# A change to a kernel

A Trainium2 kernel in raw Bass for eight cores. Each change is traced through the code before it is run; then its result is given, and at the end why.

## The inputs

The reference program's inputs, by name, type and shape, before any split over the cores:

~~~text
x: float32 [4, 128, 64, 160]
L0_conv_w1: float32 [128, 128]
L0_conv_b1: float32 [128]
L0_conv_g1: float32 [128]
L0_conv_be1: float32 [128]
L0_conv_m1: float32 [128]
L0_conv_v1: float32 [128]
L0_conv_off_w: float32 [27, 256, 3, 3]
L0_conv_off_b: float32 [27]
L0_conv_dcn_w: float32 [128, 128, 3, 3]
L0_conv_dcn_b: float32 [128]
L0_conv_g2: float32 [128]
L0_conv_be2: float32 [128]
L0_conv_m2: float32 [128]
L0_conv_v2: float32 [128]
L1_conv_kernel_td: float32 [128, 1, 9, 128]
L1_conv_kernel_dt: float32 [128, 1, 9, 128]
L1_conv_kernel_lr: float32 [128, 1, 9, 128]
L1_conv_kernel_rl: float32 [128, 1, 9, 128]
~~~

## The kernel

This version passes the check below.

~~~python
from contextlib import ExitStack
import numpy as np
import concourse.bass as bass
from concourse import mybir
F32 = mybir.dt.float32
I32 = mybir.dt.int32
U32 = mybir.dt.uint32
ALU = mybir.AluOpType
ACT = mybir.ActivationFunctionType
B, C, H, W = 4, 128, 64, 160
P = 128
CORES = 8
CORE_OF_IMAGE = (0, 2, 4, 6)
WP = W + 2
PADDED = (H + 2) * WP + 2
TAPS = 9
CORNERS = 4
PATCH = CORNERS * C
TABLE_W = W + 2
TABLE_ROWS = (H + 2) * TABLE_W
TR, TC = 4, 32
BLOCKS, JT = H // TR, W // TC
TILES = BLOCKS * JT
OFFS = 3 * TAPS
KX = 3
STRIDE = 32
SLOTS = 4
GROUP_TAPS = 3
PAIRED_TAPS = 6
FLIPS = 3
FLIP_ROWS = TR + 2
SP = 4
SW = W + 2 * SP
COL = H + 2 * SP
V_STEPS, H_STEPS = H - 1, W - 1
CUT_FIRST, CUT_STEPS = 100, 11
EPS = 1e-5
STATS = H // 2
N_CONST = 2 * P + JT * 2 * TAPS + OFFS
assert TR * TC == P and C == P and JT * TAPS <= P
def shape_constants():
    c = np.zeros((P, N_CONST), np.float32)
    c[:, 0:P] = np.eye(P, dtype=np.float32)
    c[:, P:2 * P] = np.kron(np.eye(C // 4), np.full((4, 4), 0.25))
    p, tap = np.arange(P), np.arange(TAPS)
    at = np.zeros((P, JT, 2, TAPS), np.float32)
    at[:, :, 0, :] = (p // TC)[:, None, None] + (tap // 3 - 1)
    at[:, :, 1, :] = (p % TC)[:, None, None] + (np.arange(JT) * TC)[None, :, None] + (tap % 3 - 1)
    c[:, 2 * P:N_CONST - OFFS] = at.reshape(P, -1)
    for kx in range(KX):
        c[kx * STRIDE:kx * STRIDE + OFFS, N_CONST - OFFS:] = np.eye(OFFS, dtype=np.float32)
    return c
def feat_units(b):
    return range(0, 3) if b == 0 else range(2 * b + 1, min(2 * b + 3, H // 2))
def first_fill(b):
    return sum(len(feat_units(k)) + 2 for k in range(b))
def build(nc, x, xflip, table, consts, params, w1t, offw, offb, dcnw, sweepw, out):
    with ExitStack() as ctx:
        def sb(name, shape, dt=F32):
            return ctx.enter_context(nc.sbuf_tensor(name, shape, dt))
        def sem(name):
            return ctx.enter_context(nc.semaphore(name))
        cst = sb("cst", [P, N_CONST])
        ident, avg4 = cst[:, 0:P], cst[:, P:2 * P]
        pixel_yx = cst[:, 2 * P:N_CONST - OFFS].rearrange("p (j n) -> p j n", j=JT)
        sum_kx = cst[0:KX * STRIDE, N_CONST - OFFS:]
        prm = sb("prm", [P, 10])
        w1_sb = sb("w1_sb", [P, C])
        w1r = sb("w1r", [P, C])
        offw_sb = sb("offw_sb", [P, 6, KX * STRIDE])
        offb_sb = sb("offb_sb", [P, OFFS])
        dcn_sb = sb("dcn_sb", [P, TAPS, C])
        mean_w = sb("mean_w", [P, JT, C])
        bn = sb("bn", [P, 8])
        inv1, inv2, c1, c2 = (bn[:, k:k + 1] for k in (2, 3, 4, 5))
        c1n = sb("c1n", [P, 1])
        ones = sb("ones", [P, P])
        inv2_diag = sb("inv2_diag", [P, P])
        stat = sb("stat", [P, STATS, 6])
        mv = sb("mv", [P, 2])
        dev = sb("dev", [P, 4])
        norm = sb("norm", [P, 2, 2])
        img = sb("img", [P, H, W])
        flip = sb("flip", [P, FLIPS, FLIP_ROWS * WP])
        featx = sb("featx", [P, PADDED])
        out_cols = featx[:, 0:W * H].rearrange("p (w h) -> p w h", h=H)
        ysb = sb("ysb", [P, JT, TR, TC])
        base = sb("base", [P, JT, OFFS])
        off = sb("off", [P, JT, OFFS])
        fl_i = sb("fl_i", [P, JT, 2 * TAPS], I32)
        gt = sb("gt", [P, JT, 2 * TAPS])
        fl = sb("fl", [P, JT, 2 * TAPS])
        frac = sb("frac", [P, JT, 2 * TAPS])
        row_no = sb("row_no", [P, JT, TAPS])
        mask = sb("mask", [P, JT, TAPS])
        wa = sb("wa", [P, JT, TAPS])
        wb = sb("wb", [P, JT, TAPS])
        low = sb("low", [P, JT, 2 * TAPS])
        idx = sb("idx", [P, 2, JT, TAPS], U32)
        wts = sb("wts", [P, 2, JT, TAPS, CORNERS])
        inside = sb("inside", [P, P])
        inside_t = sb("inside_t", [P, 2, P])
        corners = sb("corners", [P, SLOTS, TAPS, PATCH])
        all_corners = corners[:].rearrange("p s k n -> p (s k n)")
        sweep_w = all_corners[:, 0:TAPS * PATCH].rearrange("p (s k o) -> p s k o", s=4, o=C)
        state = all_corners[:, TAPS * PATCH:TAPS * PATCH + H * SW].rearrange("p (h w) -> p h w", w=SW)
        samp = sb("samp", [P, 3, GROUP_TAPS * P])
        dcn_mean = samp[:].rearrange("p u n -> p (u n)")[:, 0:JT * P].rearrange("p (j n) -> p j n", j=JT)
        pre = sb("pre", [P, 2, TR, TC])
        col = sb("col", [P, 2, COL])
        def bank(name):
            return ctx.enter_context(nc.psum_tensor(name, [P, 512], F32))
        turned = [bank(f"turned{u}") for u in range(3)]
        pacc = [bank(f"pacc{u}") for u in range(2)]
        pconv = [bank(f"pconv{u}") for u in range(2)]
        poff = bank("poff")
        psmall, pinside = pacc[1], poff[:, 2 * P:3 * P]
        const_in = sem("const_in")
        w1_in = sem("w1_in")
        offw_in = sem("offw_in")
        dcn_in = sem("dcn_in")
        sweep_w_in = [sem(f"sweep_w_in{s}") for s in range(4)]
        x_in = [sem(f"x_in{b}") for b in range(BLOCKS)]
        flip_in = [sem(f"flip_in{b}") for b in range(BLOCKS)]
        zeroed = sem("zeroed")
        bn_step = sem("bn_step")
        bn_root = sem("bn_root")
        stats_done = sem("stats_done")
        gn_step = sem("gn_step")
        avg_mm = sem("avg_mm")
        gn_root = sem("gn_root")
        norm_ready = sem("norm_ready")
        w1_scaled = sem("w1_scaled")
        c1_mm = sem("c1_mm")
        c1_ready = sem("c1_ready")
        dcn_scaled = sem("dcn_scaled")
        mean_mm = sem("mean_mm")
        mean_kept = sem("mean_kept")
        mean_turned = sem("mean_turned")
        mean_ready = sem("mean_ready")
        flip_ready = sem("flip_ready")
        conv_mm = sem("conv_mm")
        conv_kept = sem("conv_kept")
        off_mm = sem("off_mm")
        calc = sem("calc")
        off_ready = sem("off_ready")
        mask_ready = sem("mask_ready")
        idx_ready = sem("idx_ready")
        wts_ready = sem("wts_ready")
        inside_ready = sem("inside_ready")
        inside_mm = sem("inside_mm")
        inside_kept = sem("inside_kept")
        fetched = [[sem(f"fetched{s}_{u}") for u in range(3)] for s in range(SLOTS)]
        scaled = sem("scaled")
        blended = sem("blended")
        turn_mm = sem("turn_mm")
        samp_ready = sem("samp_ready")
        acc_mm = sem("acc_mm")
        acc_done = sem("acc_done")
        pre_ready = sem("pre_ready")
        inv2_ready = sem("inv2_ready")
        mid_ready = sem("mid_ready")
        pads_zero = sem("pads_zero")
        state_norm = sem("state_norm")
        row_mm = sem("row_mm")
        row_ready = sem("row_ready")
        col_mm = sem("col_mm")
        col_ready = sem("col_ready")
        col_kept = sem("col_kept")
        out_ready = sem("out_ready")
        out_saved = sem("out_saved")
        LEVELS = CORNERS - 1
        def tile_at(t):
            return divmod(t, JT)
        def pixels(image, t):
            b, j = tile_at(t)
            return image[:, b * TR:(b + 1) * TR, j * TC:(j + 1) * TC]
        def padded_rows(a, r0, r1):
            return a[:, r0 * WP:r1 * WP].rearrange("p (r w) -> p r w", w=WP)[:, :, 1:1 + W]
        def feat_bank(b, n):
            return turned[n] if b == 0 else pconv[n % 2]
        cuts = [*range(W, 16, -16), 16, 4, 0]
        stores = [(lo, hi) for hi, lo in zip(cuts, cuts[1:])]
        def row_of(sweep, t):
            return t + 1 if sweep == 0 else H - 2 - t
        def row_part(n, part):
            cut = CUT_FIRST - SP * (n % CUT_STEPS)
            return (0, cut) if part == 0 else (cut, W)
        def parts_needed(n, part):
            return 2 * n if part or n % CUT_STEPS == 0 else 2 * n - 1
        def col_of(sweep, t):
            return t + 1 if sweep == 2 else W - 2 - t
        norm_rows = [(0, 2), (2, 4), *((r, r + 4) for r in range(4, H, 4))]
        norm_waits = {1: 1, 2: 2, 4: 3, 8: len(norm_rows)}
        block = ctx.enter_context(nc.Block())
        @block.sync
        def _(sp):
            for b in range(BLOCKS):
                sp.dma_start(img[:, b * TR:(b + 1) * TR, :], x[:, b * TR:(b + 1) * TR, :]).then_inc(x_in[b], 16)
                if b == 0:
                    sp.dma_start(cst[:], consts).then_inc(const_in, 16)
                    sp.dma_start(prm[:], params).then_inc(const_in, 16)
                    sp.dma_start(offb_sb[:], offb.partition_broadcast(P)).then_inc(const_in, 16)
            sp.dma_start(w1_sb[:], w1t).then_inc(w1_in, 16)
            for b in range(BLOCKS):
                if b >= FLIPS:
                    sp.wait_ge(conv_mm, first_fill(b - FLIPS + 1))
                sp.dma_start(flip[:, b % FLIPS, :], xflip[:, b * TR * WP:(b * TR + FLIP_ROWS) * WP]).then_inc(flip_in[b], 16)
                if b == 0:
                    sp.dma_start(offw_sb[:], offw).then_inc(offw_in, 16)
                if b == 1:
                    sp.dma_start(dcn_sb[:], dcnw).then_inc(dcn_in, 16)
            sp.wait_ge(turn_mm, TILES - SLOTS + 1)
            for s in range(4):
                sp.dma_start(sweep_w[:, s], sweepw[:, s]).then_inc(sweep_w_in[s], 16)
            for n, (lo, hi) in enumerate(stores):
                sp.wait_ge(out_ready, W - lo)
                sp.dma_start(out[:, lo:hi, :], out_cols[:, lo:hi, :]).then_inc(out_saved, 16)
            sp.wait_ge(out_saved, 16 * len(stores))
        @block.gpsimd
        def _(pool):
            pool.memset(featx[:], 0.0).then_inc(zeroed, 1)
            for t in range(TILES):
                b, j = tile_at(t)
                s = t % SLOTS
                if j == 0:
                    pool.wait_ge(idx_ready, b + 1)
                if t >= SLOTS:
                    pool.wait_ge(turn_mm, t - SLOTS + 1)
                for k in range(TAPS):
                    u = k // GROUP_TAPS
                    pool.indirect_dma_start(
                        out=corners[:, s, k, :], out_offset=None, in_=table,
                        in_offset=bass.IndirectOffsetOnAxis(ap=idx[:, b % 2, j, k:k + 1], axis=0)).then_inc(fetched[s][u], 16)
            pool.wait_ge(turn_mm, TILES)
            pool.memset(state[:, :, 0:SP], 0.0).then_inc(pads_zero, 1)
            pool.memset(state[:, :, SP + W:SW], 0.0).then_inc(pads_zero, 1)
            pool.wait_ge(mid_ready, TILES)
            for n in range(W):
                w = W - 1 - n
                pool.wait_ge(col_ready, H_STEPS + 1 + n)
                pool.tensor_tensor(out_cols[:, w, :], img[:, :, w], col[:, (H_STEPS + n) % 2, SP:SP + H], ALU.add).then_inc(out_ready, 1)
        @block.tensor
        def _(pe):
            def group_average(n):
                for k in range(2):
                    pe.wait_ge(gn_step, 5 * n + 1 + 2 * k)
                    src = mv[:, 0:1] if k == 0 else dev[:, 1:2]
                    pe.matmul(psmall[:, k:k + 1], avg4, src, start=True, stop=True).then_inc(avg_mm, 1)
            def feats(b):
                n = first_fill(b)
                for i, unit in enumerate(feat_units(b)):
                    if b:
                        pe.wait_ge(conv_kept, n + i - 1)
                    pe.matmul(feat_bank(b, n + i)[:, 0:2 * W], w1r[:], img[:, 2 * unit:2 * unit + 2, :].rearrange("p r w -> p (r w)"),
                              start=True, stop=True).then_inc(conv_mm, 1)
            def offset_half(b, i, sources=(0, 1)):
                n = first_fill(b) + len(feat_units(b)) + i
                if 0 in sources:
                    pe.wait_ge(flip_ready, b + 1)
                if 1 in sources:
                    pe.wait_ge(conv_kept, n - i)
                for k in range(6):
                    if k // 3 in sources:
                        at = (2 * i + k % 3) * WP
                        if k < 3:
                            rows = flip[:, b % FLIPS, at:at + 2 * WP]
                        else:
                            rows = featx[:, b * TR * WP + at:b * TR * WP + at + 2 * WP]
                        mm = pe.matmul(pconv[n % 2][0:KX * STRIDE, 0:2 * WP], offw_sb[:, k, :], rows,
                                       start=(k == 0), stop=(k == 5))
                if 1 in sources:
                    mm.then_inc(conv_mm, 1)
            def keep_clock_up(n):
                for _ in range(n):
                    pe.matmul(poff[:, 0:2 * P], ident, cst[:, 0:2 * P], start=True, stop=True)
            def offsets(b):
                pe.wait_ge(conv_kept, first_fill(b + 1))
                if b:
                    pe.wait_ge(inside_kept, b)
                for j in range(JT):
                    mm = pe.matmul(poff[:, j * OFFS:(j + 1) * OFFS], ysb[0:KX * STRIDE, j].rearrange("p r c -> p (r c)"),
                                   sum_kx, start=True, stop=True)
                mm.then_inc(off_mm, 1)
            def turn_inside(b):
                pe.wait_ge(inside_ready, b + 1)
                pe.transpose(pinside, inside[:], ident).then_inc(inside_mm, 1)
            def turn(t):
                pe.wait_ge(blended, LEVELS * (t + 1))
                if t:
                    pe.wait_ge(samp_ready, t)
                else:
                    pe.wait_ge(mean_ready, 2)
                for k in range(TAPS):
                    u, i = divmod(k, GROUP_TAPS)
                    mm = pe.transpose(turned[u][:, i * P:(i + 1) * P], corners[:, t % SLOTS, k, 0:C], ident)
                mm.then_inc(turn_mm, 1)
            def product(t):
                b, j = tile_at(t)
                acc = pacc[t % 2][:, 0:P]
                if t >= 2:
                    pe.wait_ge(pre_ready, t - 1)
                if j == 0:
                    pe.wait_ge(inside_kept, b + 1)
                pe.matmul(acc, mean_w[:, j, :], inside_t[:, b % 2, :], start=True, stop=False)
                pe.matmul(acc, ident, padded_rows(featx, b * TR + 1, b * TR + 1 + TR)[:, :, j * TC:(j + 1) * TC],
                          start=False, stop=False)
                pe.wait_ge(samp_ready, t + 1)
                for k in range(TAPS):
                    u, i = divmod(k, GROUP_TAPS)
                    mm = pe.matmul(acc, dcn_sb[:, k, :], samp[:, u, i * P:(i + 1) * P], start=False, stop=(k == TAPS - 1))
                mm.then_inc(acc_mm, 1)
            pe.wait_ge(const_in, 48)
            pe.wait_ge(x_in[BLOCKS - 8], 16)
            keep_clock_up(10)
            group_average(0)
            pe.wait_ge(norm_ready, 1)
            pe.wait_ge(w1_in, 16)
            pe.matmul(psmall[:, 2:3], w1_sb[:], norm[:, 0, 1:2], start=True, stop=True).then_inc(c1_mm, 1)
            pe.wait_ge(w1_scaled, 1)
            feats(0)
            pe.wait_ge(offw_in, 16)
            for source in range(2):
                for i in range(2):
                    offset_half(0, i, (source,))
            offsets(0)
            pe.wait_ge(inv2_ready, 1)
            pe.matmul(psmall[:, P:2 * P], ones[:], inv2_diag[:], start=True, stop=True)
            pe.wait_ge(dcn_in, 16)
            for k in range(TAPS):
                mm = pe.matmul(psmall[:, 4 + k:5 + k], dcn_sb[:, k, :], norm[:, 0, 1:2], start=True, stop=True)
            mm.then_inc(mean_mm, 1)
            pe.wait_ge(mean_kept, 1 + JT)
            for j in range(JT):
                mm = pe.transpose(turned[j // 4][:, (j % 4) * P:(j % 4 + 1) * P], dcn_mean[:, j, :], ident)
            mm.then_inc(mean_turned, 1)
            turn_inside(0)
            feats(1)
            offset_half(1, 0)
            offset_half(1, 1)
            pe.wait_ge(dcn_scaled, 1)
            for t in range(TILES + 1):
                b, j = tile_at(t)
                if t >= 1:
                    product(t - 1)
                if b + 1 < BLOCKS and b and j == 0:
                    offset_half(b + 1, 1)
                if t < TILES:
                    turn(t)
                if b + 1 < BLOCKS:
                    if j == 0:
                        offsets(b + 1)
                    if j == 2:
                        turn_inside(b + 1)
                if b + 2 < BLOCKS:
                    if j == JT - 2:
                        feats(b + 2)
                    if j == JT - 1:
                        offset_half(b + 2, 0)
            keep_clock_up(4)
            group_average(1)
            keep_clock_up(2)
            pe.wait_ge(pads_zero, 2)
            pe.wait_ge(state_norm, 1)
            for sweep in range(2):
                pe.wait_ge(sweep_w_in[sweep], 16)
                for t in range(V_STEPS):
                    n = sweep * V_STEPS + t
                    prev = row_of(sweep, t - 1)
                    for part in range(2):
                        lo, hi = row_part(n, part)
                        if n:
                            pe.wait_ge(row_ready, parts_needed(n, part))
                        for k in range(TAPS):
                            for half in (slice(0, C // 2), slice(C // 2, C)):
                                mm = pe.matmul(turned[part][half, 0:hi - lo], sweep_w[:, sweep, k, half],
                                               state[:, prev, lo + k:hi + k], start=(k == 0), stop=(k == TAPS - 1))
                        mm.then_inc(row_mm, 1)
            for sweep in range(2, 4):
                pe.wait_ge(sweep_w_in[sweep], 16)
                for t in range(H_STEPS):
                    n = (sweep - 2) * H_STEPS + t
                    pe.wait_ge(col_ready, n + 1)
                    for k in range(TAPS):
                        for half in (slice(0, C // 2), slice(C // 2, C)):
                            mm = pe.matmul(turned[n % 2][half, 0:H], sweep_w[:, sweep, k, half], col[:, n % 2, k:k + H],
                                           start=(k == 0), stop=(k == TAPS - 1))
                    mm.then_inc(col_mm, 1)
                    pe.matmul(pacc[0][0:C // 2, 0:P], ident[:, 0:C // 2], ident, start=True, stop=True)
        @block.scalar
        def _(act):
            def root(n):
                act.wait_ge(gn_step, 5 * n + 4)
                act.activation(dev[:, 3:4], dev[:, 2:3], ACT.Sqrt).then_inc(gn_root, 1)
            def normalize_flip(b):
                rows = padded_rows(flip[:, b % FLIPS], 1 if b == 0 else 0, FLIP_ROWS - (1 if b == BLOCKS - 1 else 0))
                act.wait_ge(flip_in[b], 16)
                act.activation(rows, rows, ACT.Identity, bias=norm[:, 0, 1:2], scale=norm[:, 0, 0:1]).then_inc(flip_ready, 1)
            def keep_feats(b):
                n = first_fill(b)
                for i, unit in enumerate(feat_units(b)):
                    act.wait_ge(conv_mm, n + i + 1)
                    act.activation(padded_rows(featx, 2 * unit + 1, 2 * unit + 3),
                                   feat_bank(b, n + i)[:, 0:2 * W].rearrange("p (r w) -> p r w", w=W),
                                   ACT.Identity, bias=c1n[:], scale=inv1).then_inc(conv_kept, 1)
            def keep_half(b, i):
                n = first_fill(b) + len(feat_units(b)) + i
                if b:
                    act.wait_ge(off_mm, b)
                act.wait_ge(conv_mm, n + 1)
                for kx in range(KX):
                    part = slice(kx * STRIDE, (kx + 1) * STRIDE)
                    rows = pconv[n % 2][part, 0:2 * WP].rearrange("p (r w) -> p r w", w=WP)[:, :, kx:kx + W]
                    op = act.copy(ysb[part, :, 2 * i:2 * i + 2, :].rearrange("p j r c -> p r j c"),
                                  rows.rearrange("p r (j c) -> p r j c", c=TC))
                op.then_inc(conv_kept, 1)
            def masks(b):
                act.wait_ge(off_ready, b + 1)
                if b:
                    act.wait_ge(inside_ready, b)
                act.activation(mask[:], off[:, :, 2 * TAPS:OFFS], ACT.Sigmoid).then_inc(mask_ready, 1)
            def keep_inside(b):
                act.wait_ge(inside_mm, b + 1)
                act.copy(inside_t[:, b % 2, :], pinside).then_inc(inside_kept, 1)
            def scale_corner(t, u):
                b, j = tile_at(t)
                s = t % SLOTS
                if j == 0 and u == 0:
                    act.wait_ge(wts_ready, b + 1)
                act.wait_ge(fetched[s][u], 16 * GROUP_TAPS * (t // SLOTS + 1))
                for k in range(GROUP_TAPS * u, GROUP_TAPS * (u + 1)):
                    for c in range(2 if k < PAIRED_TAPS else 1):
                        corner = corners[:, s, k, c * C:(c + 1) * C]
                        op = act.activation(corner, corner, ACT.Copy, scale=wts[:, b % 2, j, k, c:c + 1])
                if u == 2:
                    op.then_inc(scaled, 1)
            def keep_samples(t):
                act.wait_ge(turn_mm, t + 1)
                if t:
                    act.wait_ge(acc_mm, t)
                for u in range(3):
                    op = act.copy(samp[:, u], turned[u][:, 0:GROUP_TAPS * P])
                op.then_inc(samp_ready, 1)
            def batch_norm(t):
                act.wait_ge(acc_mm, t + 1)
                if t >= 2:
                    act.wait_ge(mid_ready, t - 1)
                act.activation(pre[:, t % 2].rearrange("p r w -> p (r w)"), pacc[t % 2][:, 0:P], ACT.Relu, bias=c2).then_inc(pre_ready, 1)
            act.wait_ge(bn_step, 1)
            act.activation(bn[:, 6:8], bn[:, 0:2], ACT.Sqrt).then_inc(bn_root, 1)
            root(0)
            act.wait_ge(norm_ready, 1)
            act.wait_ge(zeroed, 2)
            normalize_flip(0)
            act.wait_ge(c1_ready, 1)
            keep_feats(0)
            keep_half(0, 0)
            keep_half(0, 1)
            masks(0)
            act.wait_ge(mean_turned, 1)
            for u in range(2):
                n = min(4, JT - 4 * u)
                act.copy(mean_w[:, 4 * u:4 * u + n, :].rearrange("p j o -> p (j o)"), turned[u][:, 0:n * P]).then_inc(mean_ready, 1)
            keep_inside(0)
            normalize_flip(1)
            keep_feats(1)
            keep_half(1, 0)
            keep_half(1, 1)
            for t in range(TILES + 3):
                b, j = tile_at(t)
                if t < TILES:
                    scale_corner(t, 0)
                if 2 <= t < TILES + 2:
                    keep_samples(t - 2)
                if b and b + 1 < BLOCKS:
                    if j == 0:
                        keep_feats(b + 1)
                    if j == 1:
                        keep_half(b + 1, 0)
                if b + 1 < BLOCKS and j == JT - 1:
                    keep_inside(b + 1)
                if t < TILES:
                    scale_corner(t, 1)
                if t >= 3:
                    batch_norm(t - 3)
                if t < TILES:
                    scale_corner(t, 2)
                if b and b + 1 < BLOCKS and j == 1:
                    keep_half(b + 1, 1)
                if b + 1 < BLOCKS and j == 2:
                    masks(b + 1)
                if b + 2 < BLOCKS and j == JT - 2:
                    normalize_flip(b + 2)
            root(1)
            act.wait_ge(norm_ready, 2)
            for r0, r1 in norm_rows:
                act.activation(state[:, r0:r1, SP:SP + W], img[:, r0:r1, :], ACT.Identity,
                               bias=norm[:, 1, 1:2], scale=norm[:, 1, 0:1]).then_inc(state_norm, 1)
            for t in range(H_STEPS):
                act.wait_ge(col_ready, t + 2)
                act.copy(state[:, :, SP + col_of(2, t)], col[:, (t + 1) % 2, SP:SP + H]).then_inc(col_kept, 1)
        @block.vector
        def _(dve):
            def group_norm(n):
                s0 = 5 * n
                dve.wait_ge(stats_done, BLOCKS * (n + 1))
                dve.bn_aggr(mv[:], stat[:].rearrange("p n s -> p (n s)")).then_inc(gn_step, 1)
                dve.wait_ge(gn_step, s0 + 1)
                dve.wait_ge(avg_mm, 2 * n + 1)
                dve.tensor_tensor(dev[:, 0:1], mv[:, 0:1], psmall[:, 0:1], ALU.subtract).then_inc(gn_step, 1)
                dve.wait_ge(gn_step, s0 + 2)
                dve.scalar_tensor_tensor(out=dev[:, 1:2], in0=dev[:, 0:1], scalar=dev[:, 0:1], in1=mv[:, 1:2],
                                         op0=ALU.mult, op1=ALU.add).then_inc(gn_step, 1)
                dve.wait_ge(avg_mm, 2 * n + 2)
                dve.tensor_scalar(dev[:, 2:3], psmall[:, 1:2], EPS, None, ALU.add).then_inc(gn_step, 1)
                dve.wait_ge(gn_root, n + 1)
                dve.reciprocal(norm[:, n, 0:1], dev[:, 3:4]).then_inc(gn_step, 1)
                dve.wait_ge(gn_step, s0 + 5)
                dve.scalar_tensor_tensor(out=norm[:, n, 1:2], in0=psmall[:, 0:1], scalar=-1.0, in1=norm[:, n, 0:1],
                                         op0=ALU.mult, op1=ALU.mult).then_inc(norm_ready, 1)
            links = [0]
            def link(op):
                links[0] += 1
                op.then_inc(calc, 1)
                dve.wait_ge(calc, links[0])
            ys, xs = slice(0, TAPS), slice(TAPS, 2 * TAPS)
            def row_numbers(b):
                y0 = float(b * TR)
                dve.wait_ge(off_mm, b + 1)
                link(dve.tensor_tensor(off[:], poff[:, 0:JT * OFFS].rearrange("p (j n) -> p j n", j=JT), base[:], ALU.add))
                dve.tensor_scalar(off[:, :, ys], off[:, :, ys], -1.0 - y0, H - y0, ALU.max, ALU.min)
                dve.tensor_scalar(off[:, :, xs], off[:, :, xs], -1.0, float(W), ALU.max, ALU.min).then_inc(off_ready, 1)
            def row_floors(b):
                dve.wait_ge(off_ready, b + 1)
                at = off[:, :, 0:2 * TAPS]
                link(dve.tensor_copy(fl_i[:], at))
                link(dve.tensor_copy(fl[:], fl_i[:]))
                link(dve.tensor_tensor(gt[:], fl[:], at, ALU.is_gt))
                link(dve.tensor_tensor(fl[:], fl[:], gt[:], ALU.subtract))
                dve.tensor_tensor(frac[:], at, fl[:], ALU.subtract)
                link(dve.scalar_tensor_tensor(out=row_no[:], in0=fl[:, :, ys], scalar=float(TABLE_W), in1=fl[:, :, xs],
                                              op0=ALU.mult, op1=ALU.add))
                dve.tensor_scalar(idx[:, b % 2], row_no[:], float((b * TR + 1) * TABLE_W + 1), None, ALU.add).then_inc(idx_ready, 1)
            def patch_weights(b):
                dve.wait_ge(mask_ready, b + 1)
                w = wts[:, b % 2]
                fy, fx = frac[:, :, ys], frac[:, :, xs]
                link(dve.tensor_tensor(wa[:], fx, mask[:], ALU.mult))
                link(dve.tensor_tensor(wb[:], mask[:], wa[:], ALU.subtract))
                dve.tensor_tensor(w[:, :, :, 3], fy, wa[:], ALU.mult)
                link(dve.tensor_tensor(w[:, :, :, 1], fy, wb[:], ALU.mult))
                dve.tensor_tensor(w[:, :, :, 2], wa[:], w[:, :, :, 3], ALU.subtract)
                dve.tensor_tensor(w[:, :, :, 0], wb[:], w[:, :, :, 1], ALU.subtract).then_inc(wts_ready, 1)
            def inside_weights(b):
                y0 = float(b * TR)
                if b:
                    dve.wait_ge(inside_mm, b)
                dve.tensor_scalar(low[:, :, ys], off[:, :, ys], -1.0, H - y0, ALU.mult, ALU.add)
                link(dve.tensor_scalar(low[:, :, xs], off[:, :, xs], -1.0, float(W), ALU.mult, ALU.add))
                dve.scalar_tensor_tensor(out=gt[:, :, ys], in0=off[:, :, ys], scalar=1.0 + y0, in1=low[:, :, ys], op0=ALU.add, op1=ALU.min)
                link(dve.scalar_tensor_tensor(out=gt[:, :, xs], in0=off[:, :, xs], scalar=1.0, in1=low[:, :, xs], op0=ALU.add, op1=ALU.min))
                link(dve.scalar_tensor_tensor(out=low[:, :, ys], in0=gt[:, :, ys], scalar=1.0, in1=mask[:], op0=ALU.min, op1=ALU.mult))
                dve.scalar_tensor_tensor(out=inside[:, 0:JT * TAPS].rearrange("p (j k) -> p j k", j=JT), in0=gt[:, :, xs], scalar=1.0,
                                         in1=low[:, :, ys], op0=ALU.min, op1=ALU.mult).then_inc(inside_ready, 1)
            def add_corner(t, c):
                b, j = tile_at(t)
                if c == 1:
                    dve.wait_ge(scaled, t + 1)
                    pairs = corners[:, t % SLOTS, 0:PAIRED_TAPS, :]
                    dve.tensor_tensor(pairs[:, :, 0:C], pairs[:, :, 0:C], pairs[:, :, C:2 * C], ALU.add)
                else:
                    dve.wait_ge(blended, LEVELS * t + c - 1)
                for k in range(PAIRED_TAPS if c == 1 else 0, TAPS):
                    tap = corners[:, t % SLOTS, k, :]
                    op = dve.scalar_tensor_tensor(out=tap[:, 0:C], in0=tap[:, c * C:(c + 1) * C],
                                                  scalar=wts[:, b % 2, j, k, c:c + 1], in1=tap[:, 0:C],
                                                  op0=ALU.mult, op1=ALU.add)
                op.then_inc(blended, 1)
            def finish_tile(t):
                dve.wait_ge(pre_ready, t + 1)
                dve.tensor_tensor(pixels(img, t), pixels(img, t), pre[:, t % 2], ALU.add).then_inc(mid_ready, 1)
            def block_stats(b):
                for i in range(2):
                    n = 2 * b + i
                    op = dve.bn_stats(stat[:, n, :], img[:, 2 * n:2 * n + 2, :].rearrange("p r w -> p (r w)"))
                op.then_inc(stats_done, 1)
            dve.memset(ones[:], 1.0)
            dve.memset(inside[:], 0.0)
            dve.memset(dcn_mean[:], 0.0)
            dve.memset(col[:], 0.0).then_inc(zeroed, 1)
            dve.wait_ge(const_in, 48)
            pr = prm[:].rearrange("p (l v) -> p l v", v=5)
            dve.tensor_scalar(bn[:, 0:2], pr[:, :, 4], EPS, None, ALU.add).then_inc(bn_step, 1)
            dve.wait_ge(bn_root, 1)
            dve.reciprocal(bn[:, 0:2], bn[:, 6:8]).then_inc(bn_step, 1)
            dve.wait_ge(bn_step, 2)
            dve.tensor_tensor(bn[:, 2:4], bn[:, 0:2], pr[:, :, 1], ALU.mult)
            dve.tensor_tensor(bn[:, 6:8], pr[:, :, 0], pr[:, :, 3], ALU.subtract).then_inc(bn_step, 1)
            dve.wait_ge(bn_step, 3)
            for l in range(2):
                dve.scalar_tensor_tensor(out=bn[:, 4 + l:5 + l], in0=bn[:, 6 + l:7 + l], scalar=bn[:, 2 + l:3 + l],
                                         in1=pr[:, l, 2:3], op0=ALU.mult, op1=ALU.add).then_inc(bn_step, 1)
            dve.tensor_copy(base[:], offb_sb[:].unsqueeze(1).to_broadcast([P, JT, OFFS])).then_inc(bn_step, 1)
            dve.wait_ge(bn_step, 6)
            dve.tensor_tensor(base[:, :, 0:2 * TAPS], base[:, :, 0:2 * TAPS], pixel_yx, ALU.add).then_inc(bn_step, 1)
            dve.wait_ge(bn_step, 7)
            dve.tensor_scalar(inv2_diag[:], ident, inv2, None, ALU.mult).then_inc(inv2_ready, 1)
            for b in range(BLOCKS):
                dve.wait_ge(x_in[b], 16)
                block_stats(b)
            group_norm(0)
            dve.wait_ge(norm_ready, 1)
            dve.wait_ge(w1_in, 16)
            dve.tensor_scalar(w1r[:], w1_sb[:], norm[:, 0, 0:1], None, ALU.mult).then_inc(w1_scaled, 1)
            dve.wait_ge(c1_mm, 1)
            dve.scalar_tensor_tensor(out=c1n[:], in0=psmall[:, 2:3], scalar=inv1, in1=c1, op0=ALU.mult, op1=ALU.add).then_inc(c1_ready, 1)
            row_numbers(0)
            row_floors(0)
            patch_weights(0)
            inside_weights(0)
            dve.wait_ge(mean_mm, 1)
            dve.scalar_tensor_tensor(out=dcn_sb[:], in0=dcn_sb[:], scalar=norm[:, 0, 0:1],
                                     in1=psmall[:, P:2 * P].unsqueeze(1).to_broadcast([P, TAPS, C]),
                                     op0=ALU.mult, op1=ALU.mult).then_inc(dcn_scaled, 1)
            dve.tensor_scalar(mean_w[:, 0, 0:TAPS], psmall[:, 4:4 + TAPS], inv2, None, ALU.mult).then_inc(mean_kept, 1)
            dve.wait_ge(mean_kept, 1)
            for j in range(JT):
                dve.tensor_copy(dcn_mean[:, j, j * TAPS:(j + 1) * TAPS], mean_w[:, 0, 0:TAPS]).then_inc(mean_kept, 1)
            for t in range(TILES + 3):
                b, j = tile_at(t)
                if t < TILES:
                    add_corner(t, 1)
                if t >= 3:
                    finish_tile(t - 3)
                if b + 1 < BLOCKS:
                    if j == 1:
                        row_numbers(b + 1)
                    if j == 2:
                        patch_weights(b + 1)
                if t < TILES:
                    add_corner(t, 2)
                if b + 1 < BLOCKS:
                    if j == 1:
                        row_floors(b + 1)
                    if j == 2:
                        inside_weights(b + 1)
                if t < TILES:
                    add_corner(t, 3)
                if b and j == 3:
                    dve.wait_ge(mid_ready, JT * b)
                    block_stats(b - 1)
            dve.wait_ge(mid_ready, TILES)
            block_stats(BLOCKS - 1)
            group_norm(1)
            for sweep in range(2):
                for t in range(V_STEPS):
                    n = sweep * V_STEPS + t
                    if sweep == 0 and row_of(sweep, t) in norm_waits:
                        dve.wait_ge(state_norm, norm_waits[row_of(sweep, t)])
                    for part in range(2):
                        lo, hi = row_part(n, part)
                        row = state[:, row_of(sweep, t), SP + lo:SP + hi]
                        dve.wait_ge(row_mm, 2 * n + part + 1)
                        dve.scalar_tensor_tensor(out=row, in0=turned[part][:, 0:hi - lo], scalar=0.0, in1=row,
                                                 op0=ALU.max, op1=ALU.add).then_inc(row_ready, 1)
            dve.wait_ge(row_ready, 4 * V_STEPS)
            dve.tensor_copy(col[:, 0, SP:SP + H], state[:, :, SP]).then_inc(col_ready, 1)
            for sweep in range(2, 4):
                for t in range(H_STEPS):
                    n = (sweep - 2) * H_STEPS + t
                    dve.wait_ge(col_mm, n + 1)
                    if sweep == 2 and t >= 2:
                        dve.wait_ge(col_kept, t - 1)
                    if sweep == 3:
                        if t == 0:
                            dve.wait_ge(col_kept, H_STEPS)
                        else:
                            dve.wait_ge(out_ready, t)
                    dve.scalar_tensor_tensor(out=col[:, (n + 1) % 2, SP:SP + H], in0=turned[n % 2][:, 0:H], scalar=0.0,
                                             in1=state[:, :, SP + col_of(sweep, t)], op0=ALU.max, op1=ALU.add).then_inc(col_ready, 1)
def patches(image):
    full = np.zeros((H + 3, W + 3, C), np.float32)
    full[1:1 + H, 1:1 + W] = image.transpose(1, 2, 0)
    rows = [full[dy:dy + H + 2, dx:dx + W + 2] for dx in range(2) for dy in range(2)]
    return np.concatenate(rows, -1).reshape(TABLE_ROWS, PATCH)
def kernel(x, L0_conv_w1, L0_conv_b1, L0_conv_g1, L0_conv_be1, L0_conv_m1, L0_conv_v1, L0_conv_off_w, L0_conv_off_b,
           L0_conv_dcn_w, L0_conv_dcn_b, L0_conv_g2, L0_conv_be2, L0_conv_m2, L0_conv_v2, L1_conv_kernel_td,
           L1_conv_kernel_dt, L1_conv_kernel_lr, L1_conv_kernel_rl):
    import concourse.bacc as bacc
    from concourse.bass_utils import run_bass_kernel_spmd
    order = np.concatenate([np.arange(0, 2 * TAPS, 2), np.arange(1, 2 * TAPS, 2), np.arange(2 * TAPS, OFFS)])
    offw = np.zeros((C, 2, 3, KX, STRIDE), np.float32)
    offw[..., :OFFS] = np.asarray(L0_conv_off_w)[order].reshape(OFFS, 2, C, 3, KX).transpose(2, 1, 3, 4, 0)
    weights = {
        "params": np.stack([np.asarray(a) for a in (
            L0_conv_b1, L0_conv_g1, L0_conv_be1, L0_conv_m1, L0_conv_v1,
            L0_conv_dcn_b, L0_conv_g2, L0_conv_be2, L0_conv_m2, L0_conv_v2)], 1),
        "w1t": np.asarray(L0_conv_w1).T,
        "offw": offw.reshape(C, 6, KX * STRIDE),
        "offb": np.asarray(L0_conv_off_b)[order],
        "dcnw": np.asarray(L0_conv_dcn_w).reshape(C, C, TAPS).transpose(1, 2, 0),
        "sweepw": np.stack([np.asarray(a)[:, 0].transpose(2, 1, 0) for a in (
            L1_conv_kernel_td, L1_conv_kernel_dt, L1_conv_kernel_lr, L1_conv_kernel_rl)], 1),
    }
    weights = {f"in_{k}": np.ascontiguousarray(a) for k, a in weights.items()}
    consts = {"in_consts": shape_constants()}
    x = np.asarray(x)
    images = []
    for im in range(B):
        flipped = x[im, :, :, ::-1]
        padded = np.zeros((C, PADDED), np.float32)
        padded[:, :(H + 2) * WP].reshape(C, H + 2, WP)[:, 1:1 + H, 1:1 + W] = flipped
        images.append({"in_x": np.ascontiguousarray(x[im]), "in_xflip": padded, "in_table": patches(flipped)})
    used = [{**images[im], **consts, **weights} for im in range(B)]
    spare = {k: consts.get(k, np.zeros_like(a)) for k, a in used[0].items()}
    in_maps = [used[CORE_OF_IMAGE.index(c)] if c in CORE_OF_IMAGE else spare for c in range(CORES)]
    nc = bacc.Bacc("TRN2", target_bir_lowering=False, num_devices=CORES)
    def given(name):
        a = used[0][f"in_{name}"]
        return nc.dram_tensor(f"in_{name}", a.shape, mybir.dt.from_np(a.dtype), kind="ExternalInput").ap()
    args = [given(n) for n in ("x", "xflip", "table", "consts", "params", "w1t", "offw", "offb", "dcnw", "sweepw")]
    out = nc.dram_tensor("out_0", (C, W, H), F32, kind="ExternalOutput").ap()
    build(nc, *args, out)
    r = run_bass_kernel_spmd(nc, in_maps, core_ids=list(range(CORES)))
    return np.stack([np.asarray(r.results[c]["out_0"]).transpose(0, 2, 1) for c in CORE_OF_IMAGE])
~~~

## The check

Each version is built for the chip and then run in the instruction-level simulator with its race detector on. The run must end, and the outputs must be finite and agree with the reference within bounds. A version can fail by a data race, a semaphore race, a deadlock, NaN or inf, wrong values, a read of memory that it has not written, or a refusal by the build. The simulator fills memory that was never written with NaN and refuses most reads of bytes that still belong to an earlier tile.

## Change 1, to the kernel above

~~~diff
--- before.py
+++ after.py
@@ -104,9 +104,9 @@
         all_corners = corners[:].rearrange("p s k n -> p (s k n)")
         sweep_w = all_corners[:, 0:TAPS * PATCH].rearrange("p (s k o) -> p s k o", s=4, o=C)
         state = all_corners[:, TAPS * PATCH:TAPS * PATCH + H * SW].rearrange("p (h w) -> p h w", w=SW)
-        samp = sb("samp", [P, 3, GROUP_TAPS * P])
-        dcn_mean = samp[:].rearrange("p u n -> p (u n)")[:, 0:JT * P].rearrange("p (j n) -> p j n", j=JT)
-        pre = sb("pre", [P, 2, TR, TC])
+        samp = sb("samp", [P, TAPS, 2, P])
+        dcn_mean = samp[:].rearrange("p k i n -> p (k i n)")[:, 0:JT * P].rearrange("p (j n) -> p j n", j=JT)
+        pre = sb("pre", [P, 2, 2, TR, TC])
         col = sb("col", [P, 2, COL])
         def bank(name):
             return ctx.enter_context(nc.psum_tensor(name, [P, 512], F32))
@@ -235,7 +235,7 @@
             pool.wait_ge(turn_mm, TILES)
             pool.memset(state[:, :, 0:SP], 0.0).then_inc(pads_zero, 1)
             pool.memset(state[:, :, SP + W:SW], 0.0).then_inc(pads_zero, 1)
-            pool.wait_ge(mid_ready, TILES)
+            pool.wait_ge(mid_ready, TILES // 2)
             for n in range(W):
                 w = W - 1 - n
                 pool.wait_ge(col_ready, H_STEPS + 1 + n)
@@ -295,20 +295,22 @@
                     u, i = divmod(k, GROUP_TAPS)
                     mm = pe.transpose(turned[u][:, i * P:(i + 1) * P], corners[:, t % SLOTS, k, 0:C], ident)
                 mm.then_inc(turn_mm, 1)
-            def product(t):
-                b, j = tile_at(t)
-                acc = pacc[t % 2][:, 0:P]
-                if t >= 2:
-                    pe.wait_ge(pre_ready, t - 1)
-                if j == 0:
-                    pe.wait_ge(inside_kept, b + 1)
-                pe.matmul(acc, mean_w[:, j, :], inside_t[:, b % 2, :], start=True, stop=False)
-                pe.matmul(acc, ident, padded_rows(featx, b * TR + 1, b * TR + 1 + TR)[:, :, j * TC:(j + 1) * TC],
-                          start=False, stop=False)
-                pe.wait_ge(samp_ready, t + 1)
+            def product(m):
+                acc = pacc[m % 2]
+                if m >= 2:
+                    pe.wait_ge(pre_ready, m - 1)
+                for i in range(2):
+                    b, j = tile_at(2 * m + i)
+                    half = acc[:, i * P:(i + 1) * P]
+                    if j == 0:
+                        pe.wait_ge(inside_kept, b + 1)
+                    pe.matmul(half, mean_w[:, j, :], inside_t[:, b % 2, :], start=(i == 0), stop=False)
+                    pe.matmul(half, ident, padded_rows(featx, b * TR + 1, b * TR + 1 + TR)[:, :, j * TC:(j + 1) * TC],
+                              start=False, stop=False)
+                pe.wait_ge(samp_ready, 2 * m + 2)
                 for k in range(TAPS):
-                    u, i = divmod(k, GROUP_TAPS)
-                    mm = pe.matmul(acc, dcn_sb[:, k, :], samp[:, u, i * P:(i + 1) * P], start=False, stop=(k == TAPS - 1))
+                    mm = pe.matmul(acc[:, 0:2 * P], dcn_sb[:, k, :], samp[:, k].rearrange("p i n -> p (i n)"),
+                                   start=False, stop=(k == TAPS - 1))
                 mm.then_inc(acc_mm, 1)
             pe.wait_ge(const_in, 48)
             pe.wait_ge(x_in[BLOCKS - 8], 16)
@@ -341,8 +343,8 @@
             pe.wait_ge(dcn_scaled, 1)
             for t in range(TILES + 1):
                 b, j = tile_at(t)
-                if t >= 1:
-                    product(t - 1)
+                if t % 2 == 0 and t >= 2:
+                    product(t // 2 - 1)
                 if b + 1 < BLOCKS and b and j == 0:
                     offset_half(b + 1, 1)
                 if t < TILES:
@@ -436,16 +438,17 @@
                     op.then_inc(scaled, 1)
             def keep_samples(t):
                 act.wait_ge(turn_mm, t + 1)
-                if t:
-                    act.wait_ge(acc_mm, t)
+                if t >= 2:
+                    act.wait_ge(acc_mm, t // 2)
                 for u in range(3):
-                    op = act.copy(samp[:, u], turned[u][:, 0:GROUP_TAPS * P])
+                    op = act.copy(samp[:, GROUP_TAPS * u:GROUP_TAPS * (u + 1), t % 2, :],
+                                  turned[u][:, 0:GROUP_TAPS * P].rearrange("p (k n) -> p k n", n=P))
                 op.then_inc(samp_ready, 1)
-            def batch_norm(t):
-                act.wait_ge(acc_mm, t + 1)
-                if t >= 2:
-                    act.wait_ge(mid_ready, t - 1)
-                act.activation(pre[:, t % 2].rearrange("p r w -> p (r w)"), pacc[t % 2][:, 0:P], ACT.Relu, bias=c2).then_inc(pre_ready, 1)
+            def batch_norm(m):
+                act.wait_ge(acc_mm, m + 1)
+                if m >= 2:
+                    act.wait_ge(mid_ready, m - 1)
+                act.activation(pre[:, m % 2].rearrange("p i r w -> p (i r w)"), pacc[m % 2][:, 0:2 * P], ACT.Relu, bias=c2).then_inc(pre_ready, 1)
             act.wait_ge(bn_step, 1)
             act.activation(bn[:, 6:8], bn[:, 0:2], ACT.Sqrt).then_inc(bn_root, 1)
             root(0)
@@ -481,8 +484,8 @@
                     keep_inside(b + 1)
                 if t < TILES:
                     scale_corner(t, 1)
-                if t >= 3:
-                    batch_norm(t - 3)
+                if t >= 4 and t % 2 == 0:
+                    batch_norm(t // 2 - 2)
                 if t < TILES:
                     scale_corner(t, 2)
                 if b and b + 1 < BLOCKS and j == 1:
@@ -576,9 +579,12 @@
                                                   scalar=wts[:, b % 2, j, k, c:c + 1], in1=tap[:, 0:C],
                                                   op0=ALU.mult, op1=ALU.add)
                 op.then_inc(blended, 1)
-            def finish_tile(t):
-                dve.wait_ge(pre_ready, t + 1)
-                dve.tensor_tensor(pixels(img, t), pixels(img, t), pre[:, t % 2], ALU.add).then_inc(mid_ready, 1)
+            def finish_pair(m):
+                dve.wait_ge(pre_ready, m + 1)
+                for i in range(2):
+                    t = 2 * m + i
+                    op = dve.tensor_tensor(pixels(img, t), pixels(img, t), pre[:, m % 2, i], ALU.add)
+                op.then_inc(mid_ready, 1)
             def block_stats(b):
                 for i in range(2):
                     n = 2 * b + i
@@ -630,8 +636,8 @@
                 b, j = tile_at(t)
                 if t < TILES:
                     add_corner(t, 1)
-                if t >= 3:
-                    finish_tile(t - 3)
+                if t >= 5 and t % 2 == 1:
+                    finish_pair((t - 5) // 2)
                 if b + 1 < BLOCKS:
                     if j == 1:
                         row_numbers(b + 1)
@@ -646,10 +652,10 @@
                         inside_weights(b + 1)
                 if t < TILES:
                     add_corner(t, 3)
-                if b and j == 3:
-                    dve.wait_ge(mid_ready, JT * b)
+                if b and j == JT - 1:
+                    dve.wait_ge(mid_ready, (JT * b + 1) // 2)
                     block_stats(b - 1)
-            dve.wait_ge(mid_ready, TILES)
+            dve.wait_ge(mid_ready, TILES // 2)
             block_stats(BLOCKS - 1)
             group_norm(1)
             for sweep in range(2):
~~~

### Trace

1. Hunks in order.
   - `samp` becomes `[P, TAPS, 2, P]`, `dcn_mean` is rebuilt over it, and `pre` becomes `[P, 2, 2, TR, TC]`.
   - The gpsimd wait on `mid_ready` goes from `TILES` to `TILES // 2`.
   - `product` takes a pair m, fills columns 0:256 of `pacc[m % 2]`, and increments `acc_mm` once per pair. Its call moves to even t.
   - `keep_samples` writes `samp[..., t % 2, :]` and waits for `t // 2`. `batch_norm` works per pair and is called at even t >= 4.
   - `finish_tile` becomes `finish_pair`, with one `mid_ready` increment per pair, called at odd t >= 5.
   - `block_stats` moves to `j == JT - 1`, and its `mid_ready` thresholds change, the final one included.

2. Space. `samp` grows from 4608 to 9216 bytes per partition and `pre` from 1024 to 2048. The largest tensors are corners 73728, featx 42776, img 40960 and flip 11664. Everything together comes to 204468 bytes, against about 208 KiB (212992) usable by the Trainium skill's SBUF page. That leaves about 8.5 kB, more than small alignment padding over some forty tensors needs.

3. `dcn_mean` takes the first 640 of 2304 floats of `samp`. DVE zeroes it before `zeroed`, and PE transposes it before `mean_turned`. ACT waits for `mean_turned` before its loop, so `keep_samples(0)` at ACT t=2 comes after that read. This closes.

4. Does the second half of a pair accumulate onto stale data? `start=(i == 0)` is set only on the first matmul into the bank. The Trainium skill's PSUM page says that this clears the written bits of the whole 2 KiB bank over the written quadrants, here all four. The half at columns 128:256 therefore meets clear bits: its `mean_w` matmul overwrites, the `ident` matmul adds, and the 256-wide tap matmuls add on both halves. The moving operand `samp[:, k]` is 256 contiguous floats, pixel half i first, which matches the columns. Output is 1 KiB, inside one bank. Sums are right.

5. `psmall` is `pacc[1]`, and columns 128:256 once held the broadcast of `inv2_diag`. Does pair 1 overwrite it too early? DVE reads it in the op that increments `dcn_scaled`, and PE waits for `dcn_scaled` before the loop. The tap means are read before `mean_kept`, also awaited. No overlap. `group_average(1)` waits for `gn_step` 6, which follows DVE's final `mid_ready` wait.

6. `samp` reuse. Pair m reads halves written by `keep_samples(2m)` and `(2m+1)`, through `samp_ready` 2m+2. The next writer of half 0, `keep_samples(2m+2)`, waits for `acc_mm` m+1, and half 1 waits for `acc_mm` (2m+3)//2 = m+1. For m=0, tiles 2 and 3 both wait for 1. Correct.

7. `inside_t` reuse when a pair spans blocks. Pair 2 covers tiles 4 and 5, reads slots 0 and 1, and is issued at PE t=6. Slot 0 is next written by `keep_inside(2)`, which waits for `inside_mm` 3, from the transpose at PE t=7. That transpose follows pair 2 on PE, and the skill's tensor page says matmuls complete in program order. For tile 5, `inside_kept` 2 comes from ACT t=4. Ordered.

8. `pacc` and `pre` reuse. `product(m)` waits for `pre_ready` m-1, so `batch_norm(m-2)` has left that bank. `batch_norm(m)` waits for `mid_ready` m-1, so `finish_pair(m-2)` has read that `pre` slot. Both are exact.

9. Cyclic waits mid-loop, pair m=2. PE issues the pair at t=6 and needs `samp_ready` 6, from ACT t=7. ACT `keep_samples(5)` there needs `turn_mm` 6 from PE t=5 and `acc_mm` 2 from PE t=4. `batch_norm(2)` is at ACT t=8, and `finish_pair(2)` at DVE t=9. PE turn(6) follows the pair and needs `samp_ready` 6. Each wait looks back. No cycle here.

10. `block_stats(b-1)` thresholds. At t=5b+4: b=1 gives t=9 and wants 3. `finish_pair` has run at t=5, 7 and 9, giving 3. b=2 gives t=14 and wants 5, with t=5..13 giving 5. b=15 gives t=79 and wants 38, with t=5..79 giving 38. All met.

11. The end of each loop, with 40 pairs, m=0..39. PE loops over `range(TILES + 1)`: t=80 runs `product(39)`. ACT loops over `range(TILES + 3)`, last t=82: `batch_norm(82//2 - 2)` is pair 39. DVE: does it reach the last pair too? Its `for t in range(TILES + 3):` is not altered by any hunk, so t ends at 82. The condition is `t >= 5 and t % 2 == 1` with argument `(t - 5) // 2`. t=81 gives pair 38; pair 39 would need t=83, which never comes. t=82 is even and does nothing. So 39 calls are made.

12. Who else could increment `mid_ready`? Only `finish_pair` does, so it ends at 39. After the loop DVE executes `dve.wait_ge(mid_ready, TILES // 2)`, which wants 40, on the engine that alone could supply it. DVE stops there. ACT's last demand, `batch_norm(39)` wanting 38, is met, so it goes on to `root(1)` and stops for `gn_step`. PE stops in `group_average(1)`, gpsimd on `mid_ready` 40, and sync on `out_ready`.

13. Operand legality. ACT copies from PSUM with a rearranged three-dimensional view to a strided SBUF slice, partition dim first, fp32 on both sides. `batch_norm` reads 256 contiguous floats of one bank. These give no ground for refusal.

14. Weighing. The pair accumulation, buffer reuse and mid-loop waits all hold. The missing 40th `finish_pair` is certain on every schedule, and it occurs before any output store. The forecast is a hang, with `mid_ready` at 39 against a wait for 40.

Verdict before the run: it deadlocks (chance of passing: 2 in 100).

### Result

The version deadlocked.

~~~text
DeadlockException: Deadlock detected!
simulate(): machine quiescent with 36 timeline(s) still parked — deadlock:
  core 0 I-109: parked on SemWait { wait: SyncWait { sync_type: semaphore, id: 196, ant_name: Some("out_ready"), wait_mode: sem_ge_imm, wait_value: Some(16), wait_reg: None }, receive_overhead_ns: 0 }
  core 0 I-18186: parked on SemWait { wait: SyncWait { sync_type: semaphore, id: 144, ant_name: Some("gn_step"), wait_mode: sem_ge_imm, wait_value: Some(9), wait_reg: None }, receive_overhead_ns: 8 }
  core 0 I-21389: parked on SemWait { wait: SyncWait { sync_type: semaphore, id: 188, ant_name: Some("mid_ready"), wait_mode: sem_ge_imm, wait_value: Some(40), wait_reg: None }, receive_overhead_ns: 7 }
[cut]
~~~

## Trying a fix

Step 11 found it: DVE's loop ends at t=82 while `finish_pair(39)` needs t=83. `mid_ready` therefore stays at 39 against the message's 40; the message's `gn_step` 9 is `root(1)` and its `out_ready` 16 is the first store's wait, both downstream. The list is cut.

~~~diff
--- before.py
+++ after.py
@@ -633,5 +633,5 @@
             for j in range(JT):
                 dve.tensor_copy(dcn_mean[:, j, j * TAPS:(j + 1) * TAPS], mean_w[:, 0, 0:TAPS]).then_inc(mean_kept, 1)
-            for t in range(TILES + 3):
+            for t in range(TILES + 4):
                 b, j = tile_at(t)
                 if t < TILES:
~~~

At t=83 `finish_pair(39)` runs and `mid_ready` reaches 40, which DVE and gpsimd await. `batch_norm(39)` at ACT t=82 already supplies `pre_ready` 40. The extra turn has b=16, j=3, so no corner, offset or `block_stats` call is added, and no space is used. PE's and ACT's last pairs are already reached. The remaining risk is a fault in the pairing or the sweeps that the hang hid; the reuse waits recount correctly. Chance of passing: 93 in 100.

The patched version passed the check.

The pass confirms that the extra turn supplies the last `mid_ready` increment and that nothing after the hang fails in the simulator; the patched version was not run on a chip. It cures the fault: tiles 78 and 79 are now added to `img` before the last `block_stats`. The only wait it adds is the one inside `finish_pair(39)`, for `pre_ready` 40, which `batch_norm(39)` supplies; it gives up no part of the pairing. The ACT loop's last t, 82, already runs `batch_norm(39)`, so no other loop bound needs mending.

## Why change 1 failed

The rule comes from the code: a wait above the sum of the increments issued never ends. A chip would hang too (not run). The Trainium skill's hang page lists unsatisfiable semaphore waits as a cause. Before the change the same loop bound was enough, because `finish_tile(t - 3)` at t = 82 reached tile 79.

The trace in hindsight. Step 11 decided it, by running each engine's loop to its last t; step 12 turned the difference into a count and named the consequences.

The result confirms the `mid_ready` wait for 40, the `out_ready` wait and ACT's stop on `gn_step`. PE's stop in `group_average(1)` is likely, since its line is not among those shown. The pass of the patched version bears out in the simulator the pair accumulation of step 4, the buffer reuse of steps 5 to 8 and the mid-loop waits of steps 9 and 10. No step rested on left-out lines.

To carry over. When work in a software-pipelined loop is regrouped into pairs with a new delay and parity, put the last trip of each engine's loop into the new condition, and compare the calls made with the final wait's count.
